# A change to a kernel

A Trainium2 kernel in Tile. Each change is traced through the code before it is run; then its result is given, and at the end why.

## The inputs

From the reference program:

~~~python
kernel_name = 'mk_recurrent_d1_jaxref_r2_63b9a3'
_drawn_inputs = setup_inputs
def setup_inputs(seed: int=0):
    np.random.seed(seed)
    _w = jnp.asarray
    def _L0_attn_setup():
        import jax, jax.numpy as jnp
        import numpy as np
        import math
        B, L, D, N = (8, 2048, 512, 16)
        key = jax.random.key(seed)
        k1, k2, k3, k4, k5, k6 = jax.random.split(key, 6)
        return {'x': jax.random.normal(k1, (B, L, D), dtype=jnp.float32), 'delta': jax.random.normal(k2, (D, N, 1), dtype=jnp.float32), 'alpha': jax.random.normal(k3, (D, N, 1), dtype=jnp.float32), 'beta': jax.random.normal(k4, (D, N, 1), dtype=jnp.float32), 'gamma': jax.random.normal(k5, (D, N), dtype=jnp.float32), 'omega': jax.random.normal(k6, (D,), dtype=jnp.float32)}
    _L0_attn_in = _L0_attn_setup()
    def _L0_ffn_setup():
        import jax, jax.numpy as jnp
        import numpy as np
        D_MODEL = 512
        NUM_EXPERTS = 8
        TOP_K = 2
        key = jax.random.key(seed)
        ks = jax.random.split(key, 5)
        scale = 1.0 / np.sqrt(D_MODEL)
        x = jax.random.normal(ks[0], (4, 1024, D_MODEL), dtype=jnp.float32)
        We = jax.random.uniform(ks[1], (NUM_EXPERTS, D_MODEL, D_MODEL), jnp.float32, -scale, scale)
        be = jax.random.uniform(ks[2], (NUM_EXPERTS, D_MODEL), jnp.float32, -scale, scale)
        Wg = jax.random.uniform(ks[3], (NUM_EXPERTS, D_MODEL), jnp.float32, -scale, scale)
        bg = jax.random.uniform(ks[4], (NUM_EXPERTS,), jnp.float32, -scale, scale)
        return {'x': x, 'We': We, 'be': be, 'Wg': Wg, 'bg': bg}
    _L0_ffn_in = _L0_ffn_setup()
    _d = {'L0_attn_x': _L0_attn_in['x'], 'L0_attn_delta': _L0_attn_in['delta'], 'L0_attn_alpha': _L0_attn_in['alpha'], 'L0_attn_beta': _L0_attn_in['beta'], 'L0_attn_gamma': _L0_attn_in['gamma'], 'L0_attn_omega': _L0_attn_in['omega'], 'L0_ffn_We': _L0_ffn_in['We'], 'L0_ffn_be': _L0_ffn_in['be'], 'L0_ffn_Wg': _L0_ffn_in['Wg'], 'L0_ffn_bg': _L0_ffn_in['bg']}
    _x0 = _d['L0_attn_x']
    _d['L0_attn_x'] = jax.random.normal(jax.random.fold_in(jax.random.key(seed), 1), (2, 4096, 512), dtype=_x0.dtype)
    del _x0
    return _d
def setup_inputs(seed=0):
    import zlib
    import numpy as np
    out = dict(_drawn_inputs(seed))
    spreads = {}
    factors = {'L0_ffn_be': 4.592}
    for name, (base, spread) in spreads.items():
        noise = np.random.default_rng([zlib.crc32(name.encode()), seed]).standard_normal(out[name].shape)
        drawn = base * np.exp(spread * noise) if base else spread * noise
        out[name] = jnp.asarray(drawn.astype(out[name].dtype))
    for name, factor in factors.items():
        out[name] = (out[name] * factor).astype(out[name].dtype)
    return out
~~~

## The kernel

This version passes the check below. Parts that the changes do not touch are left out, as marked.

~~~python
from contextlib import ExitStack
import concourse.bass as bass
import concourse.tile as tile
from concourse import mybir
from concourse.masks import make_identity
from concourse._compat import with_exitstack
FP = mybir.dt.float32
BF = mybir.dt.bfloat16
U32 = mybir.dt.uint32
I32 = mybir.dt.int32
AF = mybir.ActivationFunctionType
ALU = mybir.AluOpType
AX = mybir.AxisListType
P = 128
EPS = 1e-5
SX = 4
AHEAD = 6
NOWHERE = float(1 << 20)
class InOrder:
    def __init__(self, tc):
        self.tc = tc
        self.last = {}
        self.info = mybir.DependencyInfo(
            mybir.DependencyClass.NoSync, mybir.DependencyReason.SCHED_ONLY
# ... lines 25 to 27 left out
    def follow(self, made):
        before = self.last.get(made.ins.engine)
        if before is not None:
            self.tc.add_manual_dep(made.ins, before.name, self.info, reason="in order")
        self.last[made.ins.engine] = made.ins
        return made
class InOrderEngine:
    def __init__(self, order, engine):
        self.order = order
        self.engine = engine
    def __getattr__(self, name):
        make = getattr(self.engine, name)
        return lambda *args, **kwargs: self.order.follow(make(*args, **kwargs))
@with_exitstack
def tile_ssm_then_moe(
    ctx: ExitStack,
    tc: tile.TileContext,
    x: bass.AP,
    x_rev: bass.AP,
    params: bass.AP,
    omega: bass.AP,
    w_e: bass.AP,
    b_e: bass.AP,
    w_g: bass.AP,
    b_g: bass.AP,
    out: bass.AP,
    n_batch: int,
):
    nc = tc.nc
    C, _, D = x_rev.shape
    T = C * P
    NE = w_e.shape[0]
    KD = D // P
    N = params.shape[2] * P // D
    GD = P // N
    G = D // GD
    CB = C // n_batch
    NT = C + NE - 1
    QD = D // 4
    GQ = QD // GD
    NR = 4
    NP = GD // NR
    NS = 4
    TB = 4
    PSUM = bass.MemoryType.PSUM
    const = ctx.enter_context(tc.tile_pool(name="const", bufs=1))
# ... lines 74 to 97 stand in the diff
        q_chunk = abc.tile([P, G], FP)
        coef_p = abc.tile([P, G, NP], FP)
        stats = abc.tile([P, C, 4], FP)
# ... lines 101 to 266 stand in the diff
        ohs = [rtile("oh0", None, BF), rtile("oh1", None, BF)]
        tmp = rtile("tmp")
# ... lines 269 to 305 stand in the diff
            tot = ps_r.tile([P, C, NE], FP, tag="rt", name=f"tot{r}")
            io.tensor.matmul(
                tot.rearrange("p c e -> p (c e)"), ones, ohs[r].rearrange("p c e -> p (c e)"),
                start=True, stop=True,
            )
            io.vector.tensor_copy(by_e, tot.rearrange("p c e -> p e c"))
            io.vector.tensor_tensor_scan(
                upto.rearrange("p e c -> p (e c)"), mask.rearrange("p e c -> p (e c)"),
                by_e.rearrange("p e c -> p (e c)"), 0.0, ALU.mult, ALU.add,
            )
            n_t, ends, starts, one = (te[:, i, :] for i in range(4))
            io.vector.tensor_scalar(te_i, upto[:, :, C - 1], float(P - 1), None, ALU.add)
            io.vector.tensor_scalar(te_i, te_i, 7, None, ALU.arith_shift_right)
            io.vector.tensor_copy(n_t, te_i)
            io.vector.memset(one, 1.0)
# ... lines 321 to 332 stand in the diff
            pre = ps_r.tile([P, C, NE], FP, tag="rt", name=f"pre{r}")
            io.tensor.matmul(
                pre.rearrange("p c e -> p (c e)"), tri, ohs[r].rearrange("p c e -> p (c e)"),
                start=True, stop=True,
            )
# ... lines 338 to 394 stand in the diff
                io.tensor.transpose(pw[:, i, :], powers[:, i, 0:P], ident)
            w = work.tile([P, NS, P], FP, tag="w", bufs=1)
            io.vector.tensor_copy(w, pw)
            return w
        def states(u, w, decay):
            gs = slice(u * NS, (u + 1) * NS)
            ph = ps_w.tile([P, NS, NP, C], FP, tag="hw")
            for i in range(NS):
                g = u * NS + i
                for r in range(NR):
                    at = g % GQ * GD + r * NP
                    io.tensor.matmul(
                        ph[32 * r : 32 * r + 32, i, :, :], w[:, i, 32 * r : 32 * r + 32],
# ... lines 408 to 436 stand in the diff
                    ch = r * NP + d
                    for h in range(2):
                        half = slice(h * P // 2, (h + 1) * P // 2)
# ... lines 440 to 451 stand in the diff
            io.tensor.matmul(
                ps.rearrange("p c v -> p (c v)"), flip, stats.rearrange("p c v -> p (c v)"),
                start=True, stop=True,
            )
            sf = tmp.rearrange("p c e -> p (c e)")[:, 0 : 4 * C].rearrange("p (c v) -> p c v", v=4)
            io.vector.tensor_copy(sf, ps)
            io.sync.dma_start(
                out=s_dram[:, D : D + 4].rearrange("(c p) v -> p c v", p=P), in_=sf
            )
        w_all = big[:, 1:3, :].rearrange("p i (e k d) -> p (i e) k d", k=KD, d=D)
        def load_expert(e, half):
            ks = slice(half * KD // 2, (half + 1) * KD // 2)
            io.sync.dma_start(
# ... lines 465 to 470 stand in the diff
                out=s_dram[:, D * qi // 4 : D * (qi + 1) // 4].rearrange(
                    "(c p) d -> p c d", p=P
# ... lines 473 to 519 stand in the diff
            out=big[:, 4, 0 : NE * D].rearrange("p (e d) -> p e d", d=D),
            in_=b_e.to_broadcast([P, NE, D]),
        )
        for part in range(NC):
            store(3, part)
    with ExitStack() as cc:
        mp = cc.enter_context(tc.tile_pool(name="more", bufs=1))
        ps_t = cc.enter_context(tc.tile_pool(name="ps_t2", bufs=2, space=PSUM))
        ps_e = cc.enter_context(tc.tile_pool(name="ps_e", bufs=4, space=PSUM))
        w_sb = big[:, 1:3, :].rearrange("p i (e k d) -> p (i e) k d", k=KD, d=D)
        be_sb = big[:, 4, 0 : NE * D].rearrange("p (e d) -> p e d", d=D)
        spare = {4: NE * D, 3: 0, 0: 0}
        def buffers(n, region, width):
            at = spare[region]
            spare[region] = at + n * width
            assert spare[region] <= QD * C
            return [big[:, region, at + i * width : at + (i + 1) * width] for i in range(n)]
        FIRST = AHEAD + 1
        def more(n, width, name):
            return [mp.tile([P, width], FP, name=f"{name}{i}") for i in range(n)]
        xn_b = buffers(2, 4, D) + more(1, D, "xn")
        xnT_b = buffers(2, 4, D) + more(2, D, "xnT")
        yx_b = buffers(2, 4, 2 * D) + buffers(5, 3, 2 * D) + more(4, 2 * D, "yx")
        sg_b = buffers(4, 3, D + SX) + more(6, D + SX, "sg")
# ... lines 544 to 547 left out
        def gather(to, of, idx):
            io.gpsimd.indirect_dma_start(
                out=to, out_offset=None, in_=of,
                in_offset=bass.IndirectOffsetOnAxis(ap=idx, axis=0),
            )
        puts = []
        def scatter(to, r, j, of):
            put = io.gpsimd.indirect_dma_start(
                out=to, out_offset=bass.IndirectOffsetOnAxis(ap=o_idx[r][:, j : j + 1], axis=0),
                in_=of, in_offset=None, bounds_check=T - 1, oob_is_err=False,
            )
            for before in puts:
                tc.declare_no_dep(
                    put.ins, before.ins, reason="each token has one slot: other rows"
                )
            puts.append(put)
        held_e = {}
        def experts_of(r, j, engine):
            n = 4
            key = (r, j // n, engine)
            if key not in held_e:
                j0 = j // n * n
                j1 = min(j0 + n, NT)
                _, held_e[key] = nc.values_load_multi_w_load_instructions(
                    e_idx[r][0:1, j0:j1], engines=[engine], min_val=0, max_val=NE - 1,
                    skip_runtime_bounds_check_because="a count of NE - 1 comparisons",
                )
            return held_e[key][j % n]
        work_list = [(r, j) for r in range(2) for j in range(NT)]
# ... lines 577 to 581 left out
        def fetch(i):
            r, j = work_list[i]
            if r == 0 or j < FIRST:
                gather(x_of(i), x, x_idx[r][:, j : j + 1])
            if r == 1:
                gather(sg_b[j % len(sg_b)], s_dram[:, :], x_idx[r][:, j : j + 1])
        def fetch_first(i):
            r, j = work_list[i]
            gather(yx_b[i % len(yx_b)], yx_dram[:, :], x_idx[r][:, j : j + 1])
        def mean_of(i):
            m = sm[:, i % 6, :]
            io.vector.bn_stats(m[:, 0:6], x_of(i))
            io.vector.bn_aggr(m[:, 6:8], m[:, 0:6])
            io.scalar.activation(m[:, 8:9], m[:, 7:8], AF.Sqrt, bias=eps)
        def normalise(i):
            r, j = work_list[i]
            if r == 0:
                m = sm[:, i % 6, :]
                io.vector.reciprocal(m[:, 8:9], m[:, 8:9])
                mean, rstd = m[:, 6:7], m[:, 8:9]
            else:
                sg = sg_b[j % len(sg_b)]
                mean, rstd = sg[:, D + 2 : D + 3], sg[:, D + 3 : D + 4]
            io.vector.tensor_scalar(
                xn_b[i % len(xn_b)], x_of(i), mean, rstd, ALU.subtract, ALU.mult
            )
        def turn(i):
            xn = xn_b[i % len(xn_b)]
            pt = ps_t.tile([P, KD, P], FP)
            for k in range(KD):
                io.tensor.transpose(pt[:, k, :], xn[:, k * P : (k + 1) * P], ident)
            io.scalar.copy(xnT_b[i % len(xnT_b)], pt.rearrange("p k t -> p (k t)"))
        def expert(i):
            r, j = work_list[i]
            e = experts_of(r, j, mybir.EngineType.PE)
            xnT = xnT_b[i % len(xnT_b)]
            pe = ps_e.tile([P, D], FP, tag="pe")
            for k in range(KD):
                io.tensor.matmul(
                    pe, xnT[:, k * P : (k + 1) * P],
                    w_sb[:, bass.ds(e, 1), k, :].rearrange("p e d -> p (e d)"),
                    start=k == 0, stop=k == KD - 1,
                )
            return pe
        def bias_of(i):
            r, j = work_list[i]
            e = experts_of(r, j, mybir.EngineType.DVE)
            return be_sb[:, bass.ds(e, 1), :].rearrange("p e d -> p (e d)")
# ... lines 630 to 637 left out
        def take_first(i):
            w1, w2 = weights_of(i)
# ... lines 640 to 642 left out
        def add_bias(i):
            w1, w2 = weights_of(i)
            y = y_b[i % len(y_b)]
            io.vector.scalar_tensor_tensor(y, bias_of(i), w2, y, ALU.mult, ALU.add)
        def add_expert(i, pe):
            w1, w2 = weights_of(i)
# ... lines 649 to 665 left out
        held = None
# ... lines 667 to 701 left out
):
# ... lines 703 to 706 left out
    B, L, D = x.shape
    N = np.asarray(L0_attn_gamma).shape[-1]
    NE = np.asarray(L0_ffn_We).shape[0]
    C, KD = B * L // P, D // P
    def by_state(a):
        return np.asarray(a).reshape(D * N // P, P).T
    arrays = {
        "x": x.reshape(C * P, D),
        "x_rev": x.reshape(C, P, D)[:, ::-1, :],
        "params": np.stack(
            [by_state(a) for a in (L0_attn_delta, L0_attn_alpha, L0_attn_beta, L0_attn_gamma)],
            axis=1,
# ... lines 719 to 727 left out
    args = [
        nc.dram_tensor(k, a.shape, mybir.dt.from_np(a.dtype), kind="ExternalInput").ap()
        for k, a in arrays.items()
    ]
    args.append(nc.dram_tensor("out_0", (C * P, D), FP, kind="ExternalOutput").ap())
# ... lines 733 to 736 left out
~~~

## The check

Each version is built for the chip and then run in the instruction-level simulator with its race detector on. The run must end, and the outputs must be finite and agree with the reference within bounds. A version can fail by a data race, a semaphore race, a deadlock, NaN or inf, wrong values, a read of memory that it has not written, or a refusal by the build. The simulator fills memory that was never written with NaN and refuses most reads of bytes that still belong to an earlier tile. Tile gives a tile its slot at its first write; tiles of one tag take their slots in the order in which the code first writes them, while other ready work may be reordered; a deadlock over slots is found when the kernel is built.

## Change 1, to the kernel above

~~~diff
--- before.py
+++ after.py
@@ -74,24 +74,23 @@
     dram = ctx.enter_context(tc.tile_pool(name="dram", bufs=1, space=bass.MemoryType.DRAM))
     k_dram = dram.tile([D, 2 * P], FP)
     s_dram = dram.tile([T, D + SX], FP)
-    slot_dram = [dram.tile([NT * P, 1], FP, name=f"slot{r}") for r in range(2)]
     yx_dram = dram.tile([T, 2 * D], FP)
     ident = const.tile([P, P], FP)
     x_idx = [const.tile([P, NT], U32, name=f"x_idx{r}") for r in range(2)]
     o_idx = [const.tile([P, NT], U32, name=f"o_idx{r}") for r in range(2)]
     e_idx = [const.tile([P, NT], I32, name=f"e_idx{r}") for r in range(2)]
-    make_identity(nc, ident)
     eps = const.tile([P, 1], FP)
     io = InOrder(tc)
+    make_identity(io, ident)
     sm = const.tile([P, 6, 12], FP)
-    nc.gpsimd.memset(eps, EPS)
+    io.gpsimd.memset(eps, EPS)
     big = const.tile([P, 5, QD * C], FP)
     def bc(ap, *shape):
         return ap.to_broadcast(list(shape))
     with ExitStack() as ab:
         abc = ab.enter_context(tc.tile_pool(name="ab_const", bufs=1))
-        xn = big[:, 0:4, :].rearrange("p i (c d) -> p c i d", d=QD)
-        xs = [big[:, i, :].rearrange("p (c d) -> p d c", d=QD) for i in range(4)]
+        xn = big[:, 0:4, :].rearrange("p i (d c) -> p (i d) c", c=C)
+        xs = [big[:, i, :].rearrange("p (d c) -> p d c", c=C) for i in range(4)]
         steps = abc.tile([P, P + 1], FP)
         carry = abc.tile([P, NP * n_batch, CB], FP)
         lnq = abc.tile([P, G], FP)
@@ -101,166 +100,270 @@
         gate_b = abc.tile([P, NE], FP)
         flip = abc.tile([P, P], FP)
         logits = abc.tile([P, C, NE], FP)
-        ldk = ab.enter_context(tc.tile_pool(name="toep", bufs=TB))
-        state = ab.enter_context(tc.tile_pool(name="state", bufs=1))
+        toep_b = abc.tile([P, TB, GD, P], FP)
+        came_b = abc.tile([P, 2, NS * NP * C], FP)
         work = ab.enter_context(tc.tile_pool(name="ab_work", bufs=2))
-        nc.gpsimd.iota(
-            steps, pattern=[[1, P + 1]], base=0, channel_multiplier=0,
-            allow_small_or_imprecise_dtypes=True,
-        )
+        ps_w = ab.enter_context(tc.tile_pool(name="ps_w", bufs=1, space=PSUM))
+        ps_y = ab.enter_context(tc.tile_pool(name="ps_y", bufs=NR + 2, space=PSUM))
+        ps_r = ab.enter_context(tc.tile_pool(name="ps_r", bufs=1, space=PSUM))
+        def load_toep(g):
+            chans = slice(g * GD, (g + 1) * GD)
+            toep = toep_b[:, g % TB]
+            src = k_dram[chans, 0:P]
+            h = P // 2
+            for rows, cols in ((slice(h, P), slice(0, P)), (slice(0, h), slice(h, P))):
+                io.sync.dma_start(
+                    out=toep[rows, :, cols],
+                    in_=bass.AP(
+                        src.tensor, src.offset + h, [[1, h], [2 * P, GD], [1, cols.stop - cols.start]]
+                    ),
+                )
+            return toep
+        def powers_of(u):
+            gs = slice(u * NS, (u + 1) * NS)
+            powers = work.tile([P, NS, P + 1], FP, tag="powers")
+            io.gpsimd.tensor_tensor(
+                powers, bc(steps.unsqueeze(1), P, NS, P + 1),
+                bc(lnq[:, gs].unsqueeze(2), P, NS, P + 1), ALU.mult,
+            )
+            io.scalar.activation(powers, powers, AF.Exp)
+            return powers
+        def decay_of(u):
+            gs = slice(u * NS, (u + 1) * NS)
+            decay = work.tile([P, NS, NP * C], FP, tag="decay", bufs=1)
+            io.gpsimd.tensor_tensor(
+                decay, bc(carry.rearrange("p s c -> p (s c)").unsqueeze(1), P, NS, NP * C),
+                bc(q_chunk[:, gs].unsqueeze(2), P, NS, NP * C), ALU.mult,
+            )
+            return decay
         with ExitStack() as ph0:
             su = ph0.enter_context(tc.tile_pool(name="setup", bufs=1))
             xtp = ph0.enter_context(tc.tile_pool(name="xnT", bufs=2))
-            ps_t = ph0.enter_context(tc.tile_pool(name="ps_t", bufs=3, space=PSUM))
-            ps_k = ph0.enter_context(tc.tile_pool(name="ps_k", bufs=1, space=PSUM))
-            ps_g = ph0.enter_context(tc.tile_pool(name="ps_g", bufs=2, space=PSUM))
-            def late(i, n, m):
-                return big[:, i, (C - n) * QD : (C - n) * QD + m]
             LC = 4
-            xt_b = [big[:, 4, i * LC * D : (i + 1) * LC * D] for i in range(3)]
-            ex_b = [big[:, 4, (3 * LC + 2 * i) * D : (3 * LC + 2 * i + 2) * D] for i in range(2)]
-            coef_w = late(0, 16, G * 32).rearrange("p (g j) -> p g j", j=32)
-            xnT_b = [late(2, 16, KD * LC * P), late(3, 16, KD * LC * P)]
-            kp = late(1, 8, KD * 2 * P).rearrange("p (k m) -> p k m", k=KD)
+            NQ = C // LC
+            NX = 4
+            xt_b = [
+                big[:, 4, i * LC * D : (i + 1) * LC * D].rearrange("p (c d) -> p c d", d=D)
+                for i in range(NX)
+            ]
+            def load(q):
+                io.sync.dma_start(
+                    out=xt_b[q % NX], in_=x_rev[q * LC : (q + 1) * LC].rearrange("c p d -> p c d")
+                )
             par = su.tile([P, 4, G], FP)
             om = su.tile([P, KD], FP)
             wg_sb = su.tile([P, KD, 32], FP)
-            nc.gpsimd.memset(wg_sb, 0.0)
-            nc.sync.dma_start(out=par, in_=params)
-            nc.sync.dma_start(out=om, in_=omega)
-            nc.sync.dma_start(out=wg_sb[:, :, 0:NE], in_=w_g)
-            nc.sync.dma_start(out=gate_b, in_=b_g.to_broadcast([P, NE]))
+            io.sync.dma_start(out=par, in_=params)
+            load(0)
+            io.gpsimd.memset(wg_sb, 0.0)
+            io.sync.dma_start(out=om, in_=omega)
+            io.sync.dma_start(out=wg_sb[:, :, 0:NE], in_=w_g)
+            io.sync.dma_start(out=gate_b, in_=b_g.to_broadcast([P, NE]))
+            load(1)
+            load(2)
+            io.gpsimd.iota(
+                steps, pattern=[[1, P + 1]], base=0, channel_multiplier=0,
+                allow_small_or_imprecise_dtypes=True,
+            )
+            own = su.tile([P, GD], FP)
+            io.gpsimd.memset(own, 1.0)
+            io.gpsimd.affine_select(
+                out=own, in_=own, compare_op=ALU.is_ge, fill=0.0,
+                base=0, pattern=[[-N, GD]], channel_multiplier=1,
+            )
+            io.gpsimd.affine_select(
+                out=own, in_=own, compare_op=ALU.is_ge, fill=0.0,
+                base=N - 1, pattern=[[N, GD]], channel_multiplier=-1,
+            )
+            coef_w = toep_b[:, 0:2].rearrange("p b h t -> p (b h t)").rearrange(
+                "p (g j) -> p g j", j=32
+            )
+            io.gpsimd.memset(coef_w, 0.0)
             pa = su.tile([P, 2, G], FP)
             q = su.tile([P, G], FP)
             coef = su.tile([P, G], FP)
-            nc.scalar.activation(pa, par[:, 0:2, :], AF.Sigmoid)
-            nc.vector.tensor_mul(q, pa[:, 0, :], pa[:, 1, :])
-            nc.vector.tensor_scalar(q, q, -1.0, 1.0, ALU.mult, ALU.add)
-            nc.scalar.activation(lnq, q, AF.Ln)
-            nc.vector.tensor_mul(coef, pa[:, 0, :], par[:, 2, :])
-            nc.vector.scalar_tensor_tensor(
+            io.scalar.activation(pa, par[:, 0:2, :], AF.Sigmoid)
+            io.vector.tensor_mul(q, pa[:, 0, :], pa[:, 1, :])
+            io.vector.tensor_scalar(q, q, -1.0, 1.0, ALU.mult, ALU.add)
+            io.scalar.activation(lnq, q, AF.Ln)
+            io.vector.tensor_mul(coef, pa[:, 0, :], par[:, 2, :])
+            io.vector.scalar_tensor_tensor(
                 coef, par[:, 3, :], float(N) ** -0.5, coef, ALU.mult, ALU.mult
             )
-            own = su.tile([P, GD], FP)
-            nc.gpsimd.memset(own, 1.0)
-            nc.gpsimd.affine_select(
-                out=own, in_=own, compare_op=ALU.is_ge, fill=0.0,
-                base=0, pattern=[[-N, GD]], channel_multiplier=1,
-            )
-            nc.gpsimd.affine_select(
-                out=own, in_=own, compare_op=ALU.is_ge, fill=0.0,
-                base=N - 1, pattern=[[N, GD]], channel_multiplier=-1,
-            )
-            nc.gpsimd.memset(coef_w, 0.0)
+            def stats_of(q):
+                st = xtp.tile([P, LC, 6], FP, tag="st")
+                for i in range(LC):
+                    io.vector.bn_stats(st[:, i, :], xt_b[q % NX][:, i, :])
+                    io.vector.bn_aggr(stats[:, q * LC + i, 2:4], st[:, i, :])
+            stats_of(0)
             for a in range(NR):
-                nc.gpsimd.tensor_tensor(
+                io.gpsimd.tensor_tensor(
                     coef_w.rearrange("p (b a) j -> p a b j", a=NR)[:, a, :, a * GD : (a + 1) * GD],
                     bc(own.unsqueeze(1), P, G // NR, GD),
                     bc(coef.rearrange("p (b a) -> p a b", a=NR)[:, a, :].unsqueeze(2), P, G // NR, GD),
                     ALU.mult,
                 )
-            nc.gpsimd.memset(kp, 0.0)
-            k_ps = ps_k.tile([P, KD, P], FP)
+            k_ps = ps_r.tile([P, KD, P], FP, tag="rt", name="k_ps")
             for dt in range(KD):
                 for h in range(2):
-                    ex = ex_b[h].rearrange("p (j a t) -> p j a t", j=NR, a=2)
+                    ex = toep_b[:, 2 + h].rearrange("p h t -> p (h t)").rearrange(
+                        "p (j a t) -> p j a t", j=NR, a=2
+                    )
                     rates = lnq.rearrange("p (k j a) -> p k j a", k=KD, j=NR)[
                         :, dt, :, 2 * h : 2 * h + 2
                     ]
-                    nc.gpsimd.tensor_tensor(
+                    (io.vector if h == 0 else io.gpsimd).tensor_tensor(
                         ex, bc(steps[:, 0:P].unsqueeze(1).unsqueeze(1), P, NR, 2, P),
                         bc(rates.unsqueeze(3), P, NR, 2, P), ALU.mult,
                     )
                     flat = ex.rearrange("p j a t -> p (j a t)")
-                    nc.scalar.activation(flat, flat, AF.Exp)
+                    io.scalar.activation(flat, flat, AF.Exp)
                     for a in range(2):
                         for j in range(NR):
                             g = dt * 16 + j * 4 + 2 * h + a
-                            nc.tensor.matmul(
+                            io.tensor.matmul(
                                 k_ps[32 * j : 32 * j + 32, dt, :], coef_w[:, g, :], ex[:, j, a, :],
                                 start=h == 0 and a == 0, stop=h == 1 and a == 1,
                             )
-            nc.vector.tensor_copy(kp[:, :, P - 1 : 2 * P - 1], k_ps)
-            nc.vector.tensor_add(kp[:, :, P - 1], kp[:, :, P - 1], om)
-            nc.sync.dma_start(out=k_dram.rearrange("(dt p) m -> p dt m", p=P), in_=kp)
-            nc.scalar.activation(q_chunk, lnq, AF.Exp, scale=float(P))
+            io.scalar.activation(q_chunk, lnq, AF.Exp, scale=float(P))
+            kp = came_b.rearrange("p b (k m) -> p (b k) m", m=2 * P)
+            io.gpsimd.memset(kp, 0.0)
             own_p = su.tile([P, NP], FP)
-            nc.gpsimd.tensor_add(own_p, own[:, 0:NP], own[:, NP : 2 * NP])
+            io.gpsimd.tensor_add(own_p, own[:, 0:NP], own[:, NP : 2 * NP])
             for i in range(2, NR):
-                nc.gpsimd.tensor_add(own_p, own_p, own[:, i * NP : (i + 1) * NP])
-            nc.gpsimd.tensor_tensor(
+                io.gpsimd.tensor_add(own_p, own_p, own[:, i * NP : (i + 1) * NP])
+            io.gpsimd.tensor_tensor(
                 coef_p, bc(own_p.unsqueeze(1), P, G, NP), bc(coef.unsqueeze(2), P, G, NP), ALU.mult
             )
-            nc.gpsimd.memset(carry, 1.0)
-            nc.gpsimd.memset(carry[:, :, 0:1], 0.0)
-            nc.gpsimd.memset(flip, 0.0)
-            nc.gpsimd.affine_select(
-                out=flip, in_=flip, compare_op=ALU.not_equal, fill=1.0,
-                base=1 - P, pattern=[[1, P]], channel_multiplier=1,
-            )
-            for c in range(0, C, LC):
-                if c == C - 24:
-                    xt_b, xnT_b = xt_b[0:2], [xt_b[2], big[:, 4, 3 * LC * D : 4 * LC * D]]
-                xt = xt_b[c // LC % len(xt_b)].rearrange("p (c d) -> p c d", d=D)
-                nc.sync.dma_start(out=xt, in_=x_rev[c : c + LC].rearrange("c p d -> p c d"))
-                st = xtp.tile([P, LC, 6], FP, tag="st")
-                for i in range(LC):
-                    nc.vector.bn_stats(st[:, i, :], xt[:, i, :])
-                    nc.vector.bn_aggr(stats[:, c + i, 2:4], st[:, i, :])
-                rstd = stats[:, c : c + LC, 3]
-                nc.scalar.activation(rstd, rstd, AF.Sqrt, bias=eps)
-                nc.vector.reciprocal(rstd, rstd)
-                xnT = xnT_b[c // LC % 2].rearrange("p (k c t) -> p k c t", k=KD, c=LC)
-                for i in range(LC):
-                    engine = nc.gpsimd if i == LC - 1 else nc.vector
-                    engine.tensor_scalar(
-                        xn[:, c + i, :, :], xt[:, i, :].rearrange("p (i d) -> p i d", d=QD),
-                        stats[:, c + i, 2:3], stats[:, c + i, 3:4], ALU.subtract, ALU.mult,
+            io.vector.tensor_copy(kp[:, :, P - 1 : 2 * P - 1], k_ps)
+            io.vector.tensor_add(kp[:, :, P - 1], kp[:, :, P - 1], om)
+            io.sync.dma_start(out=k_dram.rearrange("(dt p) m -> p dt m", p=P), in_=kp)
+            nmr_b = [su.tile([P, LC], FP, name=f"nmr{i}") for i in range(2)]
+            def root(q):
+                rstd = stats[:, q * LC : (q + 1) * LC, 3]
+                io.scalar.activation(rstd, rstd, AF.Sqrt, bias=eps)
+            def rest(q):
+                mean, rstd = (stats[:, q * LC : (q + 1) * LC, i] for i in (2, 3))
+                io.vector.reciprocal(rstd, rstd)
+                io.vector.scalar_tensor_tensor(
+                    nmr_b[q % 2], mean, -1.0, rstd, ALU.mult, ALU.mult
+                )
+            def apply(q, i, engine):
+                c = q * LC + i
+                mean, rstd = stats[:, c, 2:3], stats[:, c, 3:4]
+                to, of = xn[:, :, c], xt_b[q % NX][:, i, :]
+                if engine is io.scalar:
+                    engine.activation(
+                        to, of, AF.Identity, bias=nmr_b[q % 2][:, i : i + 1], scale=rstd
                     )
-                    pt = ps_t.tile([P, KD, P], FP, tag="pt")
-                    for k in range(KD):
-                        nc.tensor.transpose(pt[:, k, :], xn[:, c + i, k, :], ident)
-                    nc.scalar.copy(xnT[:, :, i, :], pt)
-                lq = ps_g.tile([P, P], FP, tag="lq")
+                else:
+                    engine.tensor_scalar(to, of, mean, rstd, ALU.subtract, ALU.mult)
+            def turn_chunk(q, i):
+                pt = ps_y.tile([P, KD, P], FP, tag="py", name="pt")
+                for k in range(KD):
+                    io.tensor.transpose(
+                        pt[:, k, :], xn[:, k * P : (k + 1) * P, q * LC + i], ident
+                    )
+                io.scalar.copy(xt_b[q % NX][:, i, :], pt.rearrange("p k t -> p (k t)"))
+            def gate(q):
+                xnT = xt_b[q % NX].rearrange("p c (k t) -> p c k t", k=KD)
+                lq = ps_y.tile([P, P], FP, tag="py", name="lq")
                 for k in range(KD):
                     for i in range(LC):
-                        nc.tensor.matmul(
-                            lq[32 * i : 32 * i + 32, :], wg_sb[:, k, :], xnT[:, k, i, :],
+                        io.tensor.matmul(
+                            lq[32 * i : 32 * i + 32, :], wg_sb[:, k, :], xnT[:, i, k, :],
                             start=k == 0, stop=k == KD - 1,
                         )
                 lqs = xtp.tile([P, P], FP, tag="lqs")
-                nc.scalar.copy(lqs, lq)
-                lt = ps_t.tile([P, LC, 32], FP, tag="pt")
-                nc.tensor.transpose(lt.rearrange("p c j -> p (c j)"), lqs, ident)
-                nc.vector.tensor_add(
-                    logits[:, c : c + LC, :], lt[:, :, 0:NE], bc(gate_b.unsqueeze(1), P, LC, NE)
-                )
+                io.scalar.copy(lqs, lq)
+                return lqs
+            def gate_end(q, lqs):
+                lt = ps_y.tile([P, LC, 32], FP, tag="py", name="lt")
+                io.tensor.transpose(lt.rearrange("p c j -> p (c j)"), lqs, ident)
+                io.vector.tensor_add(
+                    logits[:, q * LC : (q + 1) * LC, :], lt[:, :, 0:NE],
+                    bc(gate_b.unsqueeze(1), P, LC, NE),
+                )
+            lqs_of = {}
+            toeps, powers = {}, {}
+            root(0)
+            rest(0)
+            for q in range(NQ + 2):
+                if q + 1 < NQ:
+                    stats_of(q + 1)
+                if q < NQ:
+                    apply(q, 0, io.vector)
+                    apply(q, 1, io.scalar)
+                    apply(q, 2, io.gpsimd)
+                    if q % 2 == 1:
+                        apply(q, 3, io.gpsimd)
+                if 1 <= q <= NQ:
+                    for i in range(LC):
+                        turn_chunk(q - 1, i)
+                if q >= 2:
+                    gate_end(q - 2, lqs_of.pop(q - 2))
+                if q + 1 < NQ:
+                    root(q + 1)
+                    rest(q + 1)
+                if q < NQ and q % 2 == 0:
+                    apply(q, 3, io.scalar)
+                if 1 <= q <= NQ:
+                    lqs_of[q - 1] = gate(q - 1)
+                if q + 3 < NQ:
+                    load(q + 3)
+                elif q + 3 == NQ:
+                    for b in range(TB):
+                        io.gpsimd.memset(toep_b[0 : P // 2, b, :, 0 : P // 2], 0.0)
+                    toeps = {g: load_toep(g) for g in range(TB - 1)}
+                if q == 3:
+                    io.gpsimd.memset(carry, 1.0)
+                    io.gpsimd.memset(carry[:, :, 0:1], 0.0)
+                    io.gpsimd.memset(
+                        came_b.rearrange("p b (i s c) -> p (b i) s c", s=n_batch, c=CB)[:, :, :, 0:1],
+                        0.0,
+                    )
+                if q == 5:
+                    io.gpsimd.memset(flip, 0.0)
+                    io.gpsimd.affine_select(
+                        out=flip, in_=flip, compare_op=ALU.not_equal, fill=1.0,
+                        base=1 - P, pattern=[[1, P]], channel_multiplier=1,
+                    )
+                if q == NQ - 1:
+                    for u in range(2):
+                        powers[u] = powers_of(u)
         rt = ab.enter_context(tc.tile_pool(name="route", bufs=1))
+        rt2 = ab.enter_context(tc.tile_pool(name="route2", bufs=3))
         def rtile(name, shape=None, dt=FP):
             return rt.tile(shape or [P, C, NE], dt, name=name)
         iota_e = rtile("iota_e", [P, NE])
-        iota_f = rtile("iota_f", [P, P])
+        iota_s = rtile("iota_s", [P, P], BF)
+        iota_f = rtile("iota_f", [P, NT])
         mask = rtile("mask", [P, NE, C], BF)
         tri = rtile("tri", [P, P], BF)
         ones = rtile("ones", [P, P], BF)
-        token = rtile("token", [P, C])
-        nc.gpsimd.iota(
+        back = rtile("back", [P, 1])
+        io.gpsimd.iota(
             iota_e, pattern=[[1, NE]], base=-NE, channel_multiplier=0,
             allow_small_or_imprecise_dtypes=True,
         )
-        nc.gpsimd.iota(
-            iota_f, pattern=[[1, P]], base=0, channel_multiplier=0,
+        io.gpsimd.memset(ones, 1.0)
+        io.gpsimd.memset(mask, 1.0)
+        io.gpsimd.memset(mask[:, :, 0:1], 0.0)
+        decay = {0: decay_of(0)}
+        io.gpsimd.iota(
+            iota_f, pattern=[[1, NT]], base=0, channel_multiplier=0,
             allow_small_or_imprecise_dtypes=True,
         )
-        nc.gpsimd.iota(
-            token, pattern=[[P, C]], base=P - 1, channel_multiplier=-1,
+        io.gpsimd.iota(
+            iota_s, pattern=[[1, P]], base=0, channel_multiplier=0,
             allow_small_or_imprecise_dtypes=True,
         )
-        nc.gpsimd.memset(mask, 1.0)
-        nc.gpsimd.memset(mask[:, :, 0:1], 0.0)
-        nc.gpsimd.memset(ones, 1.0)
-        nc.gpsimd.memset(tri, 1.0)
-        nc.gpsimd.affine_select(
+        io.gpsimd.iota(
+            back, pattern=[[1, 1]], base=P - 1, channel_multiplier=-1,
+            allow_small_or_imprecise_dtypes=True,
+        )
+        io.gpsimd.memset(tri, 1.0)
+        io.gpsimd.affine_select(
             out=tri, in_=tri, compare_op=ALU.is_gt, fill=0.0,
             base=0, pattern=[[1, P]], channel_multiplier=-1,
         )
@@ -269,37 +372,38 @@
         tmp2 = logits
         tops = [rtile("top0", [P, C]), rtile("top1", [P, C])]
         first = rtile("first", [P, C])
-        slots = [rtile(f"slots{r}", [P, C], U32) for r in range(2)]
+        lo = [rtile(f"lo{r}", [P, C]) for r in range(2)]
+        hi = [rtile(f"hi{r}", [P, C]) for r in range(2)]
+        i32 = rtile("i32", [P, 2, C], I32)
         te = rtile("te", [P, 5, NE])
         te_i = rtile("te_i", [P, NE], I32)
-        ef = rtile("ef", [P, NT])
-        by_slot = rtile("by_slot", [P, P])
-        nc.gpsimd.memset(ef, NOWHERE)
-        for r in range(2):
-            nc.sync.dma_start(out=slot_dram[r].rearrange("(p j) o -> p (j o)", j=NT), in_=ef)
-        def top2():
-            for r in range(2):
-                top, oh = tops[r], ohs[r]
-                io.vector.tensor_reduce(top, logits, AX.X, ALU.max)
-                io.vector.tensor_tensor(
-                    oh, logits, bc(top.unsqueeze(2), P, C, NE), ALU.is_equal
-                )
+        ef = rtile("ef", [P, 2, NT])
+        ts = rtile("ts", [P, 2, NT])
+        def top2(r):
+            top, oh = tops[r], ohs[r]
+            io.vector.tensor_reduce(top, logits, AX.X, ALU.max)
+            io.vector.tensor_tensor(oh, logits, bc(top.unsqueeze(2), P, C, NE), ALU.is_equal)
+            io.vector.scalar_tensor_tensor(
+                tmp, oh, -float(NE), bc(iota_e.unsqueeze(1), P, C, NE), ALU.mult, ALU.add
+            )
+            io.vector.tensor_reduce(first, tmp, AX.X, ALU.min)
+            io.vector.tensor_scalar(first, first, float(NE), None, ALU.add)
+            io.vector.tensor_tensor(
+                oh, bc(iota_e.unsqueeze(1), P, C, NE), bc(first.unsqueeze(2), P, C, NE),
+                ALU.is_equal,
+            )
+            if r == 0:
                 io.vector.scalar_tensor_tensor(
-                    tmp, oh, -float(NE), bc(iota_e.unsqueeze(1), P, C, NE), ALU.mult, ALU.add
-                )
-                io.vector.tensor_reduce(first, tmp, AX.X, ALU.min)
-                io.vector.tensor_scalar(first, first, float(NE), None, ALU.add)
-                io.vector.tensor_tensor(
-                    oh, bc(iota_e.unsqueeze(1), P, C, NE), bc(first.unsqueeze(2), P, C, NE),
-                    ALU.is_equal,
-                )
-                if r == 0:
-                    io.vector.scalar_tensor_tensor(
-                        logits, oh, -3.0e38, logits, ALU.mult, ALU.add
-                    )
-            io.vector.tensor_sub(first, tops[0], tops[1])
-            io.scalar.activation(stats[:, :, 0], first, AF.Sigmoid)
-            io.scalar.activation(stats[:, :, 1], first, AF.Sigmoid, scale=-1.0)
+                    logits, oh, -3.0e38, logits, ALU.mult, ALU.add
+                )
+            else:
+                io.vector.tensor_sub(first, tops[1], tops[0])
+                io.scalar.activation(first, first, AF.Exp)
+        def weights():
+            w1, w2 = stats[:, :, 0], stats[:, :, 1]
+            io.vector.tensor_scalar(w1, first, 1.0, None, ALU.add)
+            io.vector.reciprocal(w1, w1)
+            io.vector.tensor_mul(w2, w1, first)
         by_e = tmp.rearrange("p c e -> p (c e)").rearrange("p (e c) -> p e c", e=NE)
         upto = tmp2.rearrange("p c e -> p (c e)").rearrange("p (e c) -> p e c", e=NE)
         def count(r):
@@ -321,12 +425,13 @@
             io.vector.tensor_tensor_scan(ends, one, n_t, 0.0, ALU.mult, ALU.add)
             io.vector.tensor_sub(starts, ends, n_t)
             io.vector.tensor_scalar(starts, starts, float(P), None, ALU.mult)
-            io.vector.memset(ef, 0.0)
+            row = ef[:, 0, :]
+            io.vector.memset(row, 0.0)
             for e in range(NE - 1):
                 io.vector.scalar_tensor_tensor(
-                    ef, iota_f[:, 0:NT], ends[:, e : e + 1], ef, ALU.is_ge, ALU.add
-                )
-            io.vector.tensor_copy(e_idx[r], ef)
+                    row, iota_f, ends[:, e : e + 1], row, ALU.is_ge, ALU.add
+                )
+            io.vector.tensor_copy(e_idx[r], row)
             io.vector.tensor_sub(upto, upto, by_e)
             io.vector.tensor_add(upto, upto, bc(starts.unsqueeze(2), P, NE, C))
         def place(r):
@@ -338,57 +443,44 @@
             io.vector.tensor_add(tmp, pre, upto.rearrange("p e c -> p c e"))
             io.vector.tensor_mul(tmp, tmp, ohs[r])
             io.vector.tensor_reduce(first, tmp, AX.X, ALU.add)
-            io.vector.tensor_copy(slots[r], first)
-        kept = {0: [], 1: []}
-        def tell(r, c):
-            put = io.gpsimd.indirect_dma_start(
-                out=slot_dram[r][:, :],
-                out_offset=bass.IndirectOffsetOnAxis(ap=slots[r][:, c : c + 1], axis=0),
-                in_=token[:, c : c + 1], in_offset=None, bounds_check=NT * P - 1, oob_is_err=False,
-            )
-            for before in kept[r]:
-                tc.declare_no_dep(put.ins, before.ins, reason="each token has its own slot")
-            kept[r].append(put)
-        def read_slots(r):
-            get = io.sync.dma_start(
-                out=by_slot[0:NT, :], in_=slot_dram[r].rearrange("(j p) o -> j (p o)", p=P)
-            )
-            data = mybir.DependencyInfo(mybir.DependencyClass.Sync, mybir.DependencyReason.DATA)
-            for put in kept[r]:
-                tc.add_manual_dep(get.ins, put.ins.name, data, reason="all slots are told")
-        def index(r):
-            ts = ps_r.tile([P, NT], FP, tag="rt", name=f"ts{r}")
-            io.tensor.transpose(ts, by_slot[0:NT, :], ident[0:NT, 0:NT])
-            io.vector.tensor_copy(o_idx[r], ts)
-            io.vector.tensor_scalar(x_idx[r], ts, float(T - 1), None, ALU.min)
-        ps_w = ab.enter_context(tc.tile_pool(name="ps_w", bufs=1, space=PSUM))
-        ps_y = ab.enter_context(tc.tile_pool(name="ps_y", bufs=NR + 2, space=PSUM))
-        ps_r = ab.enter_context(tc.tile_pool(name="ps_r", bufs=1, space=PSUM))
-        adds = state.tile([P, NS * NP, n_batch, CB], FP)
-        nc.gpsimd.memset(adds[:, :, :, 0:1], 0.0)
-        def load_toep(g):
-            chans = slice(g * GD, (g + 1) * GD)
-            toep = ldk.tile([P, GD, P], FP, tag="toep")
-            src = k_dram[chans, 0:P]
-            io.sync.dma_start(
-                out=toep,
-                in_=bass.AP(src.tensor, src.offset, [[1, P], [2 * P, GD], [1, P]]),
-            )
-            return toep
-        def powers_of(u):
-            gs = slice(u * NS, (u + 1) * NS)
-            powers = work.tile([P, NS, P + 1], FP, tag="powers")
-            io.gpsimd.tensor_tensor(
-                powers, bc(steps.unsqueeze(1), P, NS, P + 1),
-                bc(lnq[:, gs].unsqueeze(2), P, NS, P + 1), ALU.mult,
-            )
-            io.scalar.activation(powers, powers, AF.Exp)
-            decay = work.tile([P, NS, NP * C], FP, tag="decay", bufs=1)
-            io.gpsimd.tensor_tensor(
-                decay, bc(carry.rearrange("p s c -> p (s c)").unsqueeze(1), P, NS, NP * C),
-                bc(q_chunk[:, gs].unsqueeze(2), P, NS, NP * C), ALU.mult,
-            )
-            return powers, decay
+            io.vector.tensor_copy(i32[:, 0, :], first)
+            io.vector.tensor_scalar(i32[:, 1, :], i32[:, 0, :], 127, None, ALU.bitwise_and)
+            io.vector.tensor_copy(lo[r], i32[:, 1, :])
+            io.vector.tensor_scalar(i32[:, 1, :], i32[:, 0, :], 7, None, ALU.arith_shift_right)
+            io.vector.tensor_copy(hi[r], i32[:, 1, :])
+        tabs, made = {}, []
+        def make(r, c):
+            at = rt2.tile([P, P], BF, tag="at")
+            io.vector.tensor_scalar(at, iota_s, lo[r][:, c : c + 1], None, ALU.is_equal)
+            val = rt2.tile([P, 2, NT], BF, tag="val")
+            for f, value, engine in ((0, float(c + 1), io.vector), (1, back, io.gpsimd)):
+                engine.tensor_scalar(
+                    val[:, f, :], iota_s[:, 0:NT], hi[r][:, c : c + 1], value,
+                    ALU.is_equal, ALU.mult,
+                )
+            made.append((r, c, at, val))
+        def put():
+            while made:
+                r, c, at, val = made.pop(0)
+                if c == 0:
+                    tabs[r] = ps_r.tile([P, 2, NT], FP, tag="rt", name=f"tab{r}")
+                io.tensor.matmul(
+                    tabs[r].rearrange("p f j -> p (f j)"), at,
+                    val.rearrange("p f j -> p (f j)"), start=c == 0, stop=c == C - 1,
+                )
+        def table_end(r):
+            io.vector.tensor_copy(ts, tabs[r])
+            row, none = ef[:, 0, :], ef[:, 1, :]
+            io.vector.scalar_tensor_tensor(
+                row, ts[:, 0, :], float(P), ts[:, 1, :], ALU.mult, ALU.add
+            )
+            io.vector.tensor_scalar(x_idx[r], row, float(-P), 0.0, ALU.add, ALU.max)
+            io.vector.tensor_scalar(
+                none, ts[:, 0, :], 0.0, NOWHERE + P, ALU.is_equal, ALU.mult
+            )
+            io.vector.scalar_tensor_tensor(
+                o_idx[r], row, float(-P), none, ALU.add, ALU.add
+            )
         def turn_powers(u, powers):
             pw = ps_w.tile([P, NS, P], FP, tag="hw")
             for i in range(NS):
@@ -408,29 +500,30 @@
                         xs[g // GQ][:, at : at + NP, :], start=True, stop=True,
                     )
             by_seq = ph.rearrange("p i d (b c) -> p (i d) b c", b=n_batch)
+            s = came_b[:, u % 2, :]
             io.vector.tensor_mul(
-                adds[:, :, :, 1:CB], by_seq[:, :, :, 0 : CB - 1],
+                s.rearrange("p (d b c) -> p d b c", b=n_batch, c=CB)[:, :, :, 1:CB],
+                by_seq[:, :, :, 0 : CB - 1],
                 bc(
                     coef_p[:, gs, :].rearrange("p g d -> p (g d)").unsqueeze(2).unsqueeze(3),
                     P, NS * NP, n_batch, CB - 1,
                 ),
             )
-            s = work.tile([P, NS, NP, C], FP, tag="s")
             io.vector.tensor_tensor_scan(
-                s.rearrange("p i d c -> p (i d c)"), decay.rearrange("p i c -> p (i c)"),
-                adds.rearrange("p d b c -> p (d b c)"), 0.0, ALU.mult, ALU.add,
-            )
-            return s
-        def outputs_begin(u, powers, s):
-            pys = [ps_y.tile([P, NS, NP, C], FP, tag="py", name=f"py{r}") for r in range(NR)]
+                s, decay.rearrange("p i c -> p (i c)"), s, 0.0, ALU.mult, ALU.add
+            )
+            return s.rearrange("p (i d c) -> p i d c", i=NS, d=NP)
+        def banks():
+            return [ps_y.tile([P, NS, NP, C], FP, tag="py", name=f"py{r}") for r in range(NR)]
+        def from_states(pys, powers, s, first):
             for i in range(NS):
                 for r in range(NR):
                     io.tensor.matmul(
                         pys[r][:, i, :, :], powers[32 * r : 32 * r + 32, i, 1 : P + 1],
-                        s[32 * r : 32 * r + 32, i, :, :], start=i == 0, stop=False,
+                        s[32 * r : 32 * r + 32, i, :, :], start=first and i == 0,
+                        stop=not first and i == NS - 1,
                     )
-            return pys
-        def outputs(u, i, pys, toep):
+        def from_chunks(u, i, pys, toep, first):
             g = u * NS + i
             for r in range(NR):
                 for d in range(NP):
@@ -440,12 +533,13 @@
                         io.tensor.matmul(
                             pys[r][half, i, d, :], toep[:, ch, half],
                             xs[g // GQ][:, g % GQ * GD + ch, :],
-                            start=False, stop=i == NS - 1 and d == NP - 1,
+                            start=first and i == 0 and d == 0,
+                            stop=not first and i == NS - 1 and d == NP - 1,
                         )
         def outputs_end(u, sq, pys):
             to = sq.rearrange("p c (s i r d) -> p s r i d c", i=NS, r=NR, d=NP)
             for r in range(NR):
-                copy = io.scalar.copy if r < NR - 1 else io.vector.tensor_copy
+                copy = io.vector.tensor_copy if r == 1 else io.scalar.copy
                 copy(to[:, u * NS % GQ // NS, r], pys[r])
         def keep_stats():
             ps = ps_r.tile([P, C, 4], FP, tag="rt", name="ps_stats")
@@ -465,6 +559,8 @@
                 out=w_all[:, e, ks], in_=w_e[e].rearrange("(k p) h -> p k h", p=P)[:, ks]
             )
         NC = 8
+        def sq_of(qi):
+            return big[:, (4, 0, 4, 0)[qi], :].rearrange("p (c d) -> p c d", d=QD)
         def store(qi, part):
             cs = slice(part * C // NC, (part + 1) * C // NC)
             io.sync.dma_start(
@@ -473,47 +569,58 @@
                 )[:, cs],
                 in_=sq_of(qi)[:, cs],
             )
-        def sq_of(qi):
-            return big[:, (4, 0, 4, 0)[qi], :].rearrange("p (c d) -> p c d", d=QD)
         between = {}
         def at(n, f, *args):
             between.setdefault(n, []).append((f, args))
-        at(0, top2)
         for r in range(2):
-            at(3 + 4 * r, count, r)
-            at(5 + 4 * r, place, r)
+            at(r, top2, r)
+            at((2, 29)[r], count, r)
+            at((3, 30)[r], place, r)
             for c in range(C):
-                at(6 + 22 * r + c // 3, tell, r, c)
-            at(31 + 22 * r, read_slots, r)
-            at(35 + 22 * r, index, r)
-        at(12, keep_stats)
+                at((4, 31)[r] + c // 3, make, r, c)
+            for n in range(C // 3 + 1):
+                at((5, 32)[r] + n, put)
+            at((6, 33)[r] + C // 3, table_end, r)
+        at(4, weights)
+        at(57, keep_stats)
         for e in range(NE):
             for half in range(2):
                 at(GQ * 2 + 1 + 4 * e + 2 * half, load_expert, e, half)
         for qi in range(3):
             for part in range(NC):
                 at(GQ * (qi + 1) + 2 + part, store, qi, part)
-        toeps = {g: load_toep(g) for g in range(TB - 1)}
-        powers, decay, s_in = {}, {}, {}
+        came = {}
         for u in range(2):
-            powers[u], decay[u] = powers_of(u)
-            s_in[u] = states(u, turn_powers(u, powers[u]), decay[u])
+            w = turn_powers(u, powers[u])
+            if u not in decay:
+                decay[u] = decay_of(u)
+            came[u] = states(u, w, decay[u])
         for u in range(G // NS):
-            pys = outputs_begin(u, powers.pop(u), s_in.pop(u))
-            ahead = u + 2 if (u + 2) * NS < G else None
+            pys = banks()
+            if u:
+                from_states(pys, powers.pop(u), came.pop(u), True)
+            ahead = u + 2 if u + 2 < G // NS else None
+            if ahead:
+                powers[ahead] = powers_of(ahead)
+                decay[ahead] = decay_of(ahead)
             for i in range(NS):
                 g = u * NS + i
                 if g + TB - 1 < G:
                     toeps[g + TB - 1] = load_toep(g + TB - 1)
-                if ahead and i == 0:
-                    powers[ahead], decay[ahead] = powers_of(ahead)
                 if ahead and i == 2:
                     w = turn_powers(ahead, powers[ahead])
-                outputs(u, i, pys, toeps.pop(g))
-                for f, args in between.pop(g, []):
+                todo = between.pop(g, [])
+                todo.sort(key=lambda job: job[0] is not put)
+                while todo and todo[0][0] is put:
+                    todo.pop(0)
+                    put()
+                from_chunks(u, i, pys, toeps.pop(g), u == 0)
+                for f, args in todo:
                     f(*args)
+            if u == 0:
+                from_states(pys, powers.pop(u), came.pop(u), False)
             if ahead:
-                s_in[ahead] = states(ahead, w, decay[ahead])
+                came[ahead] = states(ahead, w, decay[ahead])
             outputs_end(u, sq_of(u * NS // GQ), pys)
         assert not between, between
         io.sync.dma_start(
~~~

### Trace

1. Diff in order.
 - Head: `slot_dram` goes; `make_identity` and the `eps` memset go through `io`; `xn`/`xs` become (d c) views of `big`.
 - Buffers: `toep_b` [P,4,8,128] and `came_b` [P,2,512] replace pools `toep` and `state` and tag "s". `ps_w` (1), `ps_y` (6) and `ps_r` (1) open earlier.
 - Helpers: `load_toep` loads three quarters of a block; `powers_of` and `decay_of` are split.
 - Setup: software-pipelined normalise, transpose and gate over NQ=16 groups; `kp`, `ex` and `coef_w` sit in `came_b` and `toep_b`.
 - Routing: `top2(r)`, `weights`, and one-hot tables (`make`, `put`, `table_end`) replace the scatter through DRAM.
 - States and outputs: `states` scans in place; `from_states` and `from_chunks` take `first`; block u=0 does chunks before states.
 - Schedule: new `at` numbers, and `ahead` work moves to the start of a block.

2. Sizes: C=64, G=64, GD=8, NT=71, NS=4, NP=2, NR=4, CB=32. PSUM: `hw` 1, `py` 6, `rt` 1, together 8 banks; every tile is at most 2 KiB. `k_ps` is 4·128·4 = 2048 bytes. That fits exactly.

3. SBUF bytes per partition, each tile rounded to 32: const 512+3·576+32+288+163840 = 166400. abc 544+512+256+256+512+1024+32+512+2048+16384+4096 = 26176. work 2·2080+2048+2048 = 8256. route 9888, route2 3·(256+288) = 1632. Sum 212352, against 208 KiB = 212992, the usable figure the Trainium skill's SBUF page gives approximately. It leaves a few hundred bytes; no refusal follows. The setup pools need about 3.9 KB and close before route opens.

4. Does the reduced Toeplitz load leave unwritten bytes? Rows 64..127 take all columns from offset 64+(p-64)+t = p+t. Rows 0..63 take columns 64..127 from p+t. The remaining corner has p+t ≤ 126, where `kp` was zero, and `io.gpsimd.memset(toep_b[0 : P // 2, b, :, 0 : P // 2], 0.0)` fills it for all four slots at q=13, before the loads. Every byte is written.

5. Setup pipeline, q=0: `stats_of(1)`, apply 0..3, `root(1)`, `rest(1)`, `load(3)`. q=1: `turn_chunk(0,i)` overwrites `xt_b[0]` after all four applies of group 0 were issued; `load(4)` reuses slot 0 after `gate(0)` was issued. `nmr_b[q % 2]` alternates, so `apply(0,3,io.scalar)` after `rest(1)` still sees group 0's values. At q=17 only `gate_end(15)` runs. These are tracked tile accesses in code order.

6. `came_b`: `kp` views it as 4×256 and is stored before q=3 clears the column-0 entries. `states` writes columns 1..31; the scan multiplies by `carry`, 0 at column 0, so column 0 remains 0. No stale `kp` enters.

7. Tables: `tab[s,j]` sums one token per slot, so c+1 ≤ 64 and `back` ≤ 127 are exact in bf16. An empty slot gives `ts`=0: `x_idx` = max(-128,0) = 0, `o_idx` = NOWHERE. Tag "rt" runs tot0 (2), pre0 (3), tab0 (5..26, read at 27), tot1 (29), pre1 (30), tab1 (32..53, read at 54), stats (57). No two are live together.

8. Are the routing weights computed from the right bytes? `top2(1)` at g=1 leaves `first` = exp(top1 - top0). `place(0)` at g=3 executes `io.vector.tensor_reduce(first, tmp, AX.X, ALU.add)`, which puts slot numbers there. `at(4, weights)` runs afterwards and computes `w1` = 1/(1+first) from slots. Vector order is fixed by `io`, so on every schedule w1 is near 0 and w2 near 1 for nearly all tokens: finite but wrong, if the run gets that far.

9. Output accumulation for u=0: `from_chunks(..., u == 0)` sets start at i=0, d=0 in each half. Halves cover separate quadrants, so one start does not clear the other half's bits; the PSUM page of the Trainium skill puts the clearing at bank × written quadrants. Later matmuls overwrite where clear, and `from_states(..., False)` then accumulates. Sound.

10. Lifetime of `powers`: `work` has bufs=2 and `powers = work.tile([P, NS, P + 1], FP, tag="powers")` has no override, so two slots. At q=15 `powers[0]` and `powers[1]` take both. The preliminary loop only transposes them through `turn_powers`; both are still needed later.

11. Main loop, u=0: `if u:` skips `from_states`, so `powers[0]` keeps a reader ahead. `ahead` = 2, and at once `powers[ahead] = powers_of(ahead)` writes a third tile of the tag. Its slot must come from `powers[0]` or `powers[1]`. `powers[0]` is last read by `from_states(pys, powers.pop(u), came.pop(u), False)`, after the i loop; `powers[1]` by `from_states` of u=1, later still.

12. Can that reader run first? At i=2 of u=0, `w = turn_powers(ahead, powers[ahead])` issues `io.tensor.transpose(pw[:, i, :], powers[:, i, 0:P], ident)` on `powers[2]`. `follow` chains every `io.tensor` instruction to the previous one with `add_manual_dep`, so the matmuls of `from_states(0)` come after those transposes. The transposes need `powers[2]`; it needs a slot; the slot needs `from_states(0)` finished. The cycle closes inside one trip.

13. For comparison, u=1: `from_states(1)` is issued before `powers_of(3)`, so a slot comes free and no cycle forms; the old order likewise read `powers[u]` in `outputs_begin` before the third allocation. Only u=0 has its reader moved behind the transposes. `decay` (bufs=1) is free at that point, since `states(1)` was already issued.

14. Weighing: the cycle at u=0 does not depend on timing and is met when slots are assigned, at build. The weights of step 8 would give wrong values but need a run. Forecast: the build finds a deadlock over the two `powers` slots.

Verdict before the run: it deadlocks (chance of passing: 3 in 100).

### Result

The version deadlocked.

~~~text
DeadlockException: Deadlock detected!
Tile powers_1360 (needed by I-1361, InstTensorTensor from kernel.py::40) is waiting for a slot of tag 'powers' (without tag= or offset=, a tile's tag is its name) of pool 'ab_work' (bufs=2); all of that tag's slots are held by powers_1206, powers_1209.
If the tiles on a line above must be live at the same time, raise bufs= for their tag or give some of them another tag.
  line 840, in kernel: with tile.TileContext(nc) as tc:
~~~

## Trying a fix

Steps 10 to 12 found it: `powers_1360`, first written by I-1361, is the tile for `ahead` = 2; `powers_1206` and `powers_1209` are blocks 0 and 1, filling `bufs=2`. Step 8 found a second fault, `first` overwritten before `weights`, which is mended too.

~~~diff
--- before.py
+++ after.py
@@ -582,5 +582,5 @@
                 at((5, 32)[r] + n, put)
             at((6, 33)[r] + C // 3, table_end, r)
-        at(4, weights)
+        at(2, weights)
         at(57, keep_stats)
         for e in range(NE):
@@ -601,5 +601,5 @@
                 from_states(pys, powers.pop(u), came.pop(u), True)
             ahead = u + 2 if u + 2 < G // NS else None
-            if ahead:
+            if ahead and u:
                 powers[ahead] = powers_of(ahead)
                 decay[ahead] = decay_of(ahead)
@@ -608,5 +608,5 @@
                 if g + TB - 1 < G:
                     toeps[g + TB - 1] = load_toep(g + TB - 1)
-                if ahead and i == 2:
+                if ahead and u and i == 2:
                     w = turn_powers(ahead, powers[ahead])
                 todo = between.pop(g, [])
@@ -620,4 +620,7 @@
             if u == 0:
                 from_states(pys, powers.pop(u), came.pop(u), False)
+                powers[ahead] = powers_of(ahead)
+                decay[ahead] = decay_of(ahead)
+                w = turn_powers(ahead, powers[ahead])
             if ahead:
                 came[ahead] = states(ahead, w, decay[ahead])
~~~

In block 0 the last reader of `powers[0]` now precedes the write and the transposes of `powers[2]`, so a slot comes free without a third buffer, which the few hundred spare bytes could not hold. `weights` at g=2 follows `top2(1)` and precedes `place(0)`; `count(0)` leaves `first` alone. No space is added. The remaining risk is a fault in the setup pipeline or the new tables that the build failure hid. A pass is likely. Chance of passing: 84 in 100.

The patched version passed the check.

The run confirms that the build no longer deadlocks and that the outputs agree in the simulator; the patched version was not run on a chip. The patch cures the slot cycle. It gives up, in block 0 only, issuing the `ahead` powers and transposes among the chunk matmuls. Moving `from_states` to just before the transposes, inside the i loop, would also break the slot cycle, but its `stop=` would then come before the chunk matmuls of i = 2 and 3; that form was not run. The `weights` hunk was not tested alone.

## Why change 1 failed

A tile's slot comes free only after its last use, here a read, and a reader that `follow` places behind an instruction needing that slot, while all of the tag's other slots stay held, can never run. The rule is the code's chain together with the message's slot count. Before the change, `outputs_begin` read `powers[u]` ahead of the third tile's write and transposes.

For the weights, a shared tile such as `first` keeps a value only until its next writer in program order. Before the change, both sigmoids read it inside `top2`, so no routing step came between.

On a chip. The build stops while the instructions are being ordered, so no program exists and nothing reaches a chip.

The trace in hindsight. The forecast was right. Steps 10 to 12 decided it, and the run of the patched version bears them out.

Step 8 matches the code: `weights` at g=4 reads `first` after `place(0)` at g=3 has overwritten it. Its wrong values were never run, because the build stopped first. In the patched version `at(2, weights)` runs after `top2(1)` and before `place(0)`.

The deadlock message reports slots, not space. The patched version allocates the same tiles and was built, which agrees with that step's "no refusal follows". Step 5 lists all four applies of q=0 before `root(1)`, but the code issues `apply(q, 3, io.scalar)` after `rest(q + 1)` there, as the step's own later sentence says; its conclusion stands.

To carry over. When a tile's last reader is moved later in an engine chained in program order, or a newer tile's use is moved ahead of it, check that no instruction ahead of that reader on the chain needs, directly or through other instructions, a newer tile of the same tag while all `bufs` slots are held.
